# Causal ALiBi attention with a parallel top-2 mixture of experts

A Trainium2 kernel in Tile, and a series of changes to it. Each change is traced through the code, then its result is given.

The test shape has B = 4, S = 1024, E = 512, 8 experts and NF = 3, so there are 16 units of four heads, NG = 12 groups per unit and NBLK = 39 expert blocks. A first phase normalises x, computes gate logits and runs `largest` for unit 0, which finds row minima of the biased scores on VectorE and row sums by `Exp` on ScalarE. The units loop then runs `scores` and `values` for unit n, `largest` for unit n + 1 and the query/key pieces of unit n + 2 from `todo`, while `Work` spreads routing, experts and the final projection over 192 steps. TensorE writes tiles of six `s` slots and two `o` slots in PSUM, and weights, the gate's aside, arrive by DMAs issued on `nc.sync`. Every tile in SBUF or PSUM takes a slot of its tag at its first write and gives it up after its last accessor, and semaphores order engines that share a tile.

## The inputs

The reference program's inputs, by name, type and shape:

~~~text
L0_attn_x: float32 [4, 1024, 512]
L0_attn_Wq: float32 [512, 512]
L0_attn_bq: float32 [512]
L0_attn_Wk: float32 [512, 512]
L0_attn_bk: float32 [512]
L0_attn_Wv: float32 [512, 512]
L0_attn_bv: float32 [512]
L0_attn_Wo: float32 [512, 512]
L0_attn_bo: float32 [512]
L0_ffn_gate_w: float32 [8, 512]
L0_ffn_w1: float32 [8, 704, 512]
L0_ffn_w2: float32 [8, 512, 352]
~~~

## The kernel

This version passes the check below.

~~~python
import math
from contextlib import ExitStack
import concourse.bass as bass
import concourse.tile as tile
from concourse import mybir
from concourse.masks import make_identity
from concourse._compat import with_exitstack
F32 = mybir.dt.float32
BF16 = mybir.dt.bfloat16
U32 = mybir.dt.uint32
AF = mybir.ActivationFunctionType
ALU = mybir.AluOpType
PSUM = bass.MemoryType.PSUM
P = 128
EPS = 1e-5
MASKED = 1e30
HUGE = 3e38
def alibi_slopes(n):
    start = 2 ** (-(2 ** (-(math.log2(n) - 3))))
    return [start * start**i for i in range(n)]
@with_exitstack
def kernel_body(
    ctx: ExitStack,
    tc: tile.TileContext,
    x: bass.AP,
    wqT: bass.AP,
    bq: bass.AP,
    wkT: bass.AP,
    bk: bass.AP,
    wvT: bass.AP,
    bv: bass.AP,
    woT: bass.AP,
    bo: bass.AP,
    gateT: bass.AP,
    w1T: bass.AP,
    w2T: bass.AP,
    out: bass.AP,
    B: int,
):
    nc = tc.nc
    T, E = x.shape
    S = T // B
    H = 16
    D = E // H
    HC = P // D
    NC = E // P
    NT = T // P
    ST = S // P
    QB = 512
    NQ = S // QB
    QT = QB // P
    NE = gateT.shape[1]
    FI = w2T.shape[1]
    slopes = alibi_slopes(H)
    const = ctx.enter_context(tc.tile_pool(name="const", bufs=1))
    dram = ctx.enter_context(tc.tile_pool(name="dram", bufs=1, space=bass.MemoryType.DRAM))
    LG = 4
    xn_d = [dram.tile([P, NC, LG * P], F32, name=f"xn_d{g}") for g in range(NT // LG)]
    xr_d = dram.tile([T, E], F32, name="xr_d")
    o_d = [dram.tile([P, NC, QB], F32, name=f"o_d{g}") for g in range(NT // QT)]
    ident = const.tile([P, P], F32, tag="ident", name="ident")
    identb = const.tile([P, P], BF16, tag="identb", name="identb")
    TOP = 2
    BLK = 256
    BT = BLK // P
    NBLK = (T * TOP - NE) // BLK + NE
    ys_d = dram.tile([NBLK * BLK, E], F32, name="ys_d")
    slot = const.tile([P, TOP, NT], U32, tag="slot", name="slot")
    share = const.tile([P, NT, TOP], F32, tag="share", name="share")
    token = const.tile([P, NBLK * BT], U32, tag="token", name="token")
    eid = const.tile([P, NBLK], U32, tag="eid", name="eid")
    ident = const.tile([P, P], F32, tag="ident", name="ident")
    identb = const.tile([P, P], BF16, tag="identb", name="identb")
    make_identity(nc, ident)
    nc.vector.tensor_copy(identb, ident)
    bq_sb = const.tile([P, NC], F32, tag="bq", name="bq_sb")
    bk_sb = const.tile([P, NC], F32, tag="bk", name="bk_sb")
    nc.scalar.dma_start(bq_sb, bq.rearrange("(c p) -> p c", p=P))
    nc.scalar.dma_start(bk_sb, bk.rearrange("(c p) -> p c", p=P))
    bv_sb = const.tile([P, E], F32, tag="bv", name="bv_sb")
    bo_sb = const.tile([P, E], F32, tag="bo", name="bo_sb")
    nc.scalar.dma_start(bv_sb, bv.partition_broadcast(P))
    nc.scalar.dma_start(bo_sb, bo.partition_broadcast(P))
    qscale = const.tile([P, NC], F32, tag="qscale", name="qscale")
    for h in range(H):
        p0 = (h % HC) * D
        nc.gpsimd.memset(
            qscale[p0 : p0 + D, h // HC : h // HC + 1], -1.0 / (math.sqrt(D) * slopes[h])
        )
    with ExitStack() as actx:
        wp = actx.enter_context(tc.tile_pool(name="wp", bufs=1))
        qkv = actx.enter_context(tc.tile_pool(name="qkv", bufs=1))
        sp = actx.enter_context(tc.tile_pool(name="sp", bufs=2))
        ps_s = actx.enter_context(tc.tile_pool(name="ps_s", bufs=6, space=PSUM))
        ps_o = actx.enter_context(tc.tile_pool(name="ps_o", bufs=2, space=PSUM))
        rel = wp.tile([P, S], F32, tag="rel", name="rel")
        nc.gpsimd.iota(
            rel,
            pattern=[[-1, S]],
            base=S - P,
            channel_multiplier=1,
            allow_small_or_imprecise_dtypes=True,
        )
        nc.gpsimd.affine_select(
            out=rel,
            in_=rel,
            compare_op=ALU.is_ge,
            fill=MASKED,
            base=S - P,
            pattern=[[-1, S]],
            channel_multiplier=1,
        )
        NK = ST
        place = wp.tile([P, NK], F32, tag="place", name="place")
        nc.gpsimd.iota(
            place,
            pattern=[[P, NK]],
            base=-(S - QB),
            channel_multiplier=1,
            allow_small_or_imprecise_dtypes=True,
        )
        slope_sb = wp.tile([P, H], F32, tag="slope", name="slope_sb")
        kbias = wp.tile([P, H, NK], F32, tag="kbias", name="kbias")
        for h in range(H):
            nc.gpsimd.memset(slope_sb[:, h : h + 1], slopes[h])
            nc.gpsimd.tensor_scalar(kbias[:, h, :], place, slopes[h], None, ALU.mult)
        qplace = wp.tile([P, QT, HC], F32, tag="qplace", name="qplace")
        nc.gpsimd.iota(
            qplace,
            pattern=[[P, QT], [0, HC]],
            base=0,
            channel_multiplier=1,
            allow_small_or_imprecise_dtypes=True,
        )
        quarter = wp.tile([P, P], BF16, tag="quarter", name="quarter")
        nc.gpsimd.memset(quarter, 1.0)
        ones_b = wp.tile([P, P], BF16, tag="ones_b", name="ones_b")
        nc.gpsimd.memset(ones_b, 1.0)
        for h in range(HC):
            r = slice(h * D, (h + 1) * D)
            for base, sign in ((3 * D, 1), (-3 * D + D - 1, -1)):
                nc.gpsimd.affine_select(
                    out=quarter[r],
                    in_=quarter[r],
                    compare_op=ALU.is_ge,
                    fill=0.0,
                    base=base,
                    pattern=[[sign, P]],
                    channel_multiplier=-sign * D,
                )
            nc.gpsimd.memset(quarter[h * D : h * D + 3, :], 0.0)
        INV = 3 + P // D
        pick_inv = wp.tile([P, D], BF16, tag="pick_inv", name="pick_inv")
        for h in range(HC):
            nc.gpsimd.memset(pick_inv[h * D : (h + 1) * D, :], 1.0)
            nc.gpsimd.memset(pick_inv[h * D : h * D + INV, :], 0.0)
        terms = []
        for k in range(2):
            t3 = wp.tile([P, QT, HC, D], BF16, tag=f"terms{k}", name=f"terms{k}")
            nc.gpsimd.memset(t3, 0.0)
            for r in range(1, P // D):
                nc.gpsimd.memset(t3[: r * D, :, :, 3 + r : 4 + r], MASKED)
            terms.append(t3)
        wv_sb = wp.tile([P, NC, E], F32, tag="wv", name="wv_sb")
        wo_sb = wp.tile([P, NC, E], F32, tag="wo", name="wo_sb")
        def load_wide():
            nc.sync.dma_start(wv_sb, wvT.rearrange("(i p) o -> p i o", p=P))
            nc.sync.dma_start(wo_sb, woT.rearrange("(i p) o -> p i o", p=P))
        units = [(b, c) for b in range(B) for c in range(NC)]
        xnT, qs, ks, vs, oTs, mTs = {}, {}, {}, {}, {}, {}
        lctx = ExitStack()
        ln = lctx.enter_context(tc.tile_pool(name="ln", bufs=2))
        def once(name, shape, dtype=F32):
            return ln.tile(shape, dtype, tag=name, name=name, bufs=1)
        eps = once("eps", [P, 1])
        nc.gpsimd.memset(eps, EPS)
        gate_sb = once("gate", [P, NC, NE])
        nc.scalar.dma_start(gate_sb, gateT.rearrange("(c p) n -> p c n", p=P))
        iota_row = once("iota_row", [P, P])
        nc.gpsimd.iota(
            iota_row, pattern=[[1, P]], base=0, channel_multiplier=0, allow_small_or_imprecise_dtypes=True
        )
        iota_col = once("iota_col", [P, 1])
        nc.gpsimd.iota(
            iota_col, pattern=[[0, 1]], base=0, channel_multiplier=1, allow_small_or_imprecise_dtypes=True
        )
        top = once("top", [P, NT, 8])
        idx = once("idx", [P, NT, 8], U32)
        xgs, rstds, xTs, lgTs = {}, {}, {}, {}
        def load_group(g):
            if g < NT // LG:
                for t in range(g * LG, (g + 1) * LG):
                    xgs[t] = ln.tile([P, E], F32, tag="xg", name=f"xg{t}", bufs=2 * LG + 1)
                    nc.sync.dma_start(xgs[t], x[t * P : (t + 1) * P, :])
        def norm_rows(g):
            mv = ln.tile([P, LG, 2], F32, tag="mv", name=f"mv{g}")
            for n in range(LG):
                stats = ln.tile([P, 6], F32, tag="stats", name=f"stats{g}_{n}")
                nc.vector.bn_stats(stats, xgs[g * LG + n])
                nc.vector.bn_aggr(mv[:, n, :], stats)
            rstd = ln.tile([P, LG, 1], F32, tag="rstd", name=f"rstd{g}")
            nc.scalar.activation(rstd, mv[:, :, 1:2], AF.Sqrt, bias=eps)
            nc.vector.reciprocal(rstd, rstd)
            for n in range(LG):
                xg = xgs[g * LG + n]
                eng = nc.vector if g < NQ else nc.gpsimd
                eng.tensor_scalar(
                    xg, xg, mv[:, n, 0:1], rstd[:, n, :], ALU.subtract, ALU.mult
                )
        def norm_turn(g):
            b, s = g // NQ, g % NQ
            if b == 0:
                xT = qkv.tile([P, NC, QB], F32, tag="xnT", name=f"xnT_{b}_{s}", bufs=2)
                xnT[b, s] = xT
            else:
                xT = ln.tile([P, NC, QB], F32, tag="xT", name=f"xT{g}", bufs=1)
            xTs[g] = xT
            for n in range(LG):
                t = g * LG + n
                xg = xgs.pop(t)
                ptr = ps_s.tile([P, NC, P], F32, tag="s", name=f"ptr{t}")
                for c in range(NC):
                    nc.tensor.transpose(ptr[:, c, :], xg[:, c * P : (c + 1) * P], ident)
                nc.scalar.copy(xT[:, :, n * P : (n + 1) * P], ptr)
                nc.sync.dma_start(xr_d[t * P : (t + 1) * P, :], xg)
            load_group(g + 2)
        def norm_gate(g):
            xT = xTs.pop(g)
            plg = ps_s.tile([NE, LG * P], F32, tag="s", name=f"plg{g}")
            for c in range(NC):
                nc.tensor.matmul(
                    plg, lhsT=gate_sb[:, c, :], rhs=xT[:, c, :], start=(c == 0), stop=(c == NC - 1)
                )
            if g >= NQ:
                nc.sync.dma_start(xn_d[g], xT)
            lgT = ln.tile([NE, LG * P], F32, tag="lgT", name=f"lgT{g}", bufs=1)
            nc.scalar.copy(lgT, plg)
            lgTs[g] = lgT
        def norm_top(g):
            lgT = lgTs.pop(g)
            plt = ps_s.tile([P, LG, NE], F32, tag="s", name=f"plt{g}")
            for n in range(LG):
                nc.tensor.transpose(plt[:, n, :], lgT[:, n * P : (n + 1) * P], ident[:NE, :NE])
            logits = ln.tile([P, LG, NE], F32, tag="logits", name=f"logits{g}")
            nc.vector.tensor_copy(logits, plt)
            for n in range(LG):
                t = g * LG + n
                nc.vector.max(top[:, t, :], logits[:, n, :])
                nc.vector.max_index(idx[:, t, :], top[:, t, :], logits[:, n, :])
        def route():
            idf = once("idf", [P, NT, 2])
            nc.vector.tensor_copy(idf, idx[:, :, 0:2])
            iota = once("iota", [P, NE])
            nc.gpsimd.iota(
                iota, pattern=[[1, NE]], base=0, channel_multiplier=0, allow_small_or_imprecise_dtypes=True
            )
            ex = once("ex", [P, NT, 1])
            nc.vector.tensor_tensor(ex, top[:, :, 1:2], top[:, :, 0:1], ALU.subtract)
            nc.scalar.activation(ex, ex, AF.Exp)
            nc.vector.tensor_scalar(share[:, :, 0:1], ex, 1.0, None, ALU.add)
            nc.vector.reciprocal(share[:, :, 0:1], share[:, :, 0:1])
            nc.vector.tensor_tensor(share[:, :, 1:2], share[:, :, 0:1], ex, ALU.mult)
            picks = [once(f"pick{j}", [P, NE, NT]) for j in range(TOP)]
            for j in range(TOP):
                nc.vector.tensor_tensor(
                    picks[j],
                    iota.unsqueeze(2).to_broadcast([P, NE, NT]),
                    idf[:, :, j].unsqueeze(1).to_broadcast([P, NE, NT]),
                    ALU.is_equal,
                )
            picked = once("picked", [P, NE, NT], BF16)
            nc.vector.tensor_tensor(picked, picks[0], picks[1], ALU.add)
            before = once("before", [P, P], BF16)
            nc.gpsimd.memset(before, 1.0)
            nc.gpsimd.affine_select(
                out=before,
                in_=before,
                compare_op=ALU.is_gt,
                fill=0.0,
                base=0,
                pattern=[[1, P]],
                channel_multiplier=-1,
            )
            every = once("every", [P, P], BF16)
            nc.gpsimd.memset(every, 1.0)
            pcnt = ps_s.tile([P, 2, NE * NT], F32, tag="s", name="pcnt")
            for k, w in enumerate((before, every)):
                nc.tensor.matmul(
                    pcnt[:, k, :],
                    lhsT=w,
                    rhs=picked.rearrange("p e t -> p (e t)"),
                    start=True,
                    stop=True,
                )
            counts = once("counts", [P, 2, NE, NT])
            nc.vector.tensor_copy(counts.rearrange("p k e t -> p k (e t)"), pcnt)
            in_tile = counts[:, 1]
            yield
            def prefix(src, n, name):
                d, k = 1, 0
                while d < n:
                    dst = once(f"{name}{k % 2}", list(src.shape))
                    nc.vector.tensor_copy(dst[..., :d], src[..., :d])
                    nc.vector.tensor_tensor(dst[..., d:], src[..., d:], src[..., : n - d], ALU.add)
                    src, d, k = dst, 2 * d, k + 1
                return src
            upto = prefix(in_tile, NT, "upto")
            yield
            count = upto[:, :, NT - 1]
            NB = T // BLK
            steps = once("steps", [P, NB])
            nc.gpsimd.iota(
                steps, pattern=[[BLK, NB]], base=0, channel_multiplier=0, allow_small_or_imprecise_dtypes=True
            )
            more = once("more", [P, NE, NB])
            nc.vector.tensor_tensor(
                more,
                count.unsqueeze(2).to_broadcast([P, NE, NB]),
                steps.unsqueeze(1).to_broadcast([P, NE, NB]),
                ALU.is_gt,
            )
            blocks = once("blocks", [P, NE])
            nc.vector.tensor_reduce(blocks, more, mybir.AxisListType.X, ALU.add)
            ends = prefix(blocks, NE, "ends")
            first = once("first", [P, NE])
            nc.vector.tensor_tensor(first, ends, blocks, ALU.subtract)
            nc.vector.tensor_scalar(first, first, float(BLK), None, ALU.mult)
            rank = once("rank", [P, NE, NT])
            nc.vector.tensor_tensor(
                rank, counts[:, 0], upto, ALU.add
            )
            nc.vector.tensor_tensor(rank, rank, in_tile, ALU.subtract)
            nc.vector.tensor_tensor(
                rank, rank, first.unsqueeze(2).to_broadcast([P, NE, NT]), ALU.add
            )
            yield
            slotf = once("slotf", [P, TOP, NT])
            for j in range(TOP):
                nc.vector.tensor_tensor(picks[j], picks[j], rank, ALU.mult)
                nc.vector.tensor_reduce(
                    slotf[:, j, :], picks[j].rearrange("p e t -> p t e"), mybir.AxisListType.X, ALU.add
                )
            nc.vector.tensor_copy(slot, slotf)
            bnum = once("bnum", [P, NBLK])
            nc.gpsimd.iota(
                bnum, pattern=[[1, NBLK]], base=0, channel_multiplier=0, allow_small_or_imprecise_dtypes=True
            )
            over = once("over", [P, NBLK, NE])
            nc.vector.tensor_tensor(
                over,
                bnum.unsqueeze(2).to_broadcast([P, NBLK, NE]),
                ends.unsqueeze(1).to_broadcast([P, NBLK, NE]),
                ALU.is_ge,
            )
            nc.vector.tensor_reduce(bnum, over, mybir.AxisListType.X, ALU.add)
            nc.vector.tensor_scalar(eid, bnum, float(NE - 1), None, ALU.min)
            yield
            COLS = NBLK * BT
            part = once("part", [P, 2, TOP, NT], U32)
            nc.vector.tensor_scalar(part[:, 0], slot, 7, None, ALU.logical_shift_right)
            nc.vector.tensor_scalar(part[:, 1], slot, P - 1, None, ALU.bitwise_and)
            partf = once("partf", [P, 2, TOP, NT])
            nc.vector.tensor_copy(partf, part)
            table = once("table", [P, 2, COLS])
            nc.vector.memset(table, 0.0)
            CH = 4
            for t0 in range(0, NT, CH):
                ts = slice(t0, t0 + CH)
                place_ = ln.tile([P, TOP, CH, P], BF16, tag="xg", name=f"place_{t0}", bufs=2 * LG + 1)
                for k in range(TOP * CH):
                    j, t = k // CH, t0 + k % CH
                    nc.gpsimd.tensor_scalar(
                        place_[:, j, k % CH, :],
                        iota_row,
                        partf[:, 1, j, t : t + 1],
                        None,
                        ALU.is_equal,
                    )
                col = ln.tile([P, TOP, CH, COLS], BF16, tag="col", name=f"col{t0}", bufs=1)
                nc.vector.tensor_tensor(
                    col,
                    iota_row[:, :COLS].unsqueeze(1).unsqueeze(1).to_broadcast([P, TOP, CH, COLS]),
                    partf[:, 0, :, ts].unsqueeze(3).to_broadcast([P, TOP, CH, COLS]),
                    ALU.is_equal,
                )
                both = ln.tile([P, TOP, CH, 2, COLS], BF16, tag="both", name=f"both{t0}")
                nc.vector.tensor_scalar(both[:, :, :, 0, :], col, iota_col, None, ALU.mult)
                nc.vector.tensor_tensor(
                    both[:, :, :, 1, :],
                    col,
                    iota_row[:, ts]
                    .unsqueeze(1)
                    .unsqueeze(3)
                    .to_broadcast([P, TOP, CH, COLS]),
                    ALU.mult,
                )
                ps = ps_s.tile([P, 2 * COLS], F32, tag="s", name=f"ptab{t0}")
                for k in range(TOP * CH):
                    nc.tensor.matmul(
                        ps,
                        lhsT=place_[:, k // CH, k % CH, :],
                        rhs=both[:, k // CH, k % CH].rearrange("p v c -> p (v c)"),
                        start=(k == 0),
                        stop=(k == TOP * CH - 1),
                    )
                nc.vector.tensor_tensor(
                    table, table, ps.rearrange("p (v c) -> p v c", v=2), ALU.add
                )
                yield
            nc.vector.scalar_tensor_tensor(
                token, table[:, 1, :], float(P), table[:, 0, :], ALU.mult, ALU.add
            )
        def load_x(b):
            for s in range(NQ):
                t = qkv.tile([P, NC, QB], F32, tag="xnT", name=f"xnT_{b}_{s}", bufs=2)
                nc.sync.dma_start(t, xn_d[b * NQ + s])
                xnT[b, s] = t
        def qk_pieces(b, c):
            cols = slice(c * P, (c + 1) * P)
            if c == 0 and b > 0:
                load_x(b)
            ws = {}
            for name, w in (("q", wqT), ("k", wkT)):
                t = wp.tile([P, NC, P], F32, tag="wqk", name=f"w{name}_{b}_{c}", bufs=3)
                nc.sync.dma_start(t, w[:, cols].rearrange("(i p) o -> p i o", p=P))
                ws[name] = t
            def piece(which, s):
                ps = ps_s.tile([P, QB], F32, tag="s", name=f"p{which}_{b}_{c}_{s}")
                for i in range(NC):
                    nc.tensor.matmul(
                        ps,
                        lhsT=ws[which][:, i, :],
                        rhs=xnT[b, s][:, i, :],
                        start=(i == 0),
                        stop=(i == NC - 1),
                    )
                dst = qkv.tile([P, QB], F32, tag=which, name=f"{which}_{b}_{c}_{s}", bufs=5)
                if which == "q":
                    nc.vector.tensor_scalar(
                        dst, ps, bq_sb[:, c : c + 1], qscale[:, c : c + 1], ALU.add, ALU.mult
                    )
                    qs[b, c, s] = dst
                else:
                    nc.scalar.activation(dst, ps, AF.Identity, bias=bk_sb[:, c : c + 1])
                    ks[b, c, s] = dst
            return [lambda w=w, s=s: piece(w, s) for s in range(NQ) for w in "qk"]
        def v_pieces(b):
            def piece(t):
                ps = ps_s.tile([P, E], F32, tag="s", name=f"pv_{b}_{t}")
                for i in range(NC):
                    nc.tensor.matmul(
                        ps,
                        lhsT=xnT[b, t // QT][:, i, (t % QT) * P : (t % QT + 1) * P],
                        rhs=wv_sb[:, i, :],
                        start=(i == 0),
                        stop=(i == NC - 1),
                    )
                v = qkv.tile([P, E], F32, tag="v", name=f"v_{b}_{t}", bufs=12)
                nc.vector.tensor_tensor(v, ps, bv_sb, ALU.add)
                vs[b, t] = v
            return [lambda t=t: piece(t) for t in range(ST)]
        FCH = [(f, min(P, FI - f)) for f in range(0, FI, P)]
        NF = len(FCH)
        w1r = w1T.rearrange("n (c p) (g f) -> n p c g f", p=P, g=2)
        def expert_pieces():
            es, w1s, w2s, rows, xsT, acts = {}, {}, {}, {}, {}, {}
            def load_w1(k, f):
                if k == NBLK:
                    return
                if k not in es:
                    es[k] = nc.sync.value_load(eid[0:1, k : k + 1], min_val=0, max_val=NE - 1)
                f0, m = FCH[f]
                w = phase["ex"].tile([P, NC, 2, P], F32, tag="w1", name=f"w1_{k}_{f}", bufs=3)
                for c in range(NC):
                    nc.sync.dma_start(
                        w[:, c, :, :m],
                        w1r[bass.ds(es[k], 1), :, c, :, f0 : f0 + m].rearrange("o p g f -> p (o g) f"),
                    )
                w1s[k, f] = w
            def load_w2(k):
                if k == NBLK:
                    return
                for f, (f0, m) in enumerate(FCH):
                    w = phase["ex"].tile([P, E], F32, tag="w2", name=f"w2_{k}_{f}", bufs=4)
                    nc.sync.dma_start(
                        w[:m, :],
                        w2T[bass.ds(es[k], 1), f0 : f0 + m, :].rearrange("o p e -> p (o e)"),
                    )
                    w2s[k, f] = w
            def load_rows(k):
                if k == NBLK:
                    return
                for n in range(BT):
                    r = phase["ex"].tile([P, E], F32, tag="xs", name=f"xs_{k}_{n}", bufs=4)
                    i = k * BT + n
                    nc.gpsimd.indirect_dma_start(
                        out=r[:, :],
                        out_offset=None,
                        in_=xr_d[:, :],
                        in_offset=bass.IndirectOffsetOnAxis(ap=token[:, i : i + 1], axis=0),
                    )
                    rows[k, n] = r
            def turn(k):
                if k == NBLK:
                    return
                xsT[k] = phase["ex"].tile([P, NC, BLK], F32, tag="xsT", name=f"xsT_{k}", bufs=2)
                for n in range(BT):
                    ps = ps_s.tile([P, NC, P], F32, tag="s", name=f"pxs_{k}_{n}")
                    r = rows.pop((k, n))
                    for c in range(NC):
                        nc.tensor.transpose(ps[:, c, :], r[:, c * P : (c + 1) * P], ident)
                    nc.vector.tensor_copy(xsT[k][:, :, n * P : (n + 1) * P], ps)
            def up(k, f):
                f0, m = FCH[f]
                if f == 0:
                    acts[k] = phase["ex"].tile([P, NF, BLK], F32, tag="act", name=f"act_{k}", bufs=2)
                w = w1s.pop((k, f))
                ps = ps_s.tile([P, 2, BLK], F32, tag="s", name=f"pgu_{k}_{f}")
                for gu in range(2):
                    for c in range(NC):
                        nc.tensor.matmul(
                            ps[:m, gu, :],
                            lhsT=w[:, c, gu, :m],
                            rhs=xsT[k][:, c, :],
                            start=(c == 0),
                            stop=(c == NC - 1),
                        )
                th = phase["ex"].tile([P, BLK], F32, tag="th", name=f"th_{k}_{f}", bufs=2)
                nc.scalar.activation(th[:m, :], ps[:m, 0, :], AF.Tanh, scale=0.5)
                nc.vector.scalar_tensor_tensor(
                    th[:m, :], th[:m, :], 1.0, ps[:m, 0, :], ALU.add, ALU.mult
                )
                nc.vector.scalar_tensor_tensor(
                    acts[k][:m, f, :], th[:m, :], 0.5, ps[:m, 1, :], ALU.mult, ALU.mult
                )
                load_w1(k + 1, f)
            def down(k, n):
                y = ps_s.tile([P, E], F32, tag="s", name=f"ye_{k}_{n}")
                for f, (_, m) in enumerate(FCH):
                    nc.tensor.matmul(
                        y,
                        lhsT=acts[k][:m, f, n * P : (n + 1) * P],
                        rhs=w2s[k, f][:m, :],
                        start=(f == 0),
                        stop=(f == NF - 1),
                    )
                r = phase["ex"].tile([P, E], F32, tag="ye", name=f"yr_{k}_{n}", bufs=2)
                nc.vector.tensor_copy(r, y)
                r0 = k * BLK + n * P
                nc.sync.dma_start(ys_d[r0 : r0 + P, :], r)
                if n == BT - 1:
                    load_w2(k + 1)
            def begin():
                for f in range(NF):
                    load_w1(0, f)
                load_w2(0)
                load_rows(0)
                turn(0)
                load_rows(1)
            def next_rows(k):
                turn(k + 1)
                load_rows(k + 2) if k + 2 <= NBLK else None
            pieces = [begin]
            for k in range(NBLK + 1):
                for i in range(NF):
                    if k < NBLK:
                        pieces.append(lambda k=k, i=i: up(k, i))
                    if k > 0 and i < BT:
                        pieces.append(lambda k=k, i=i: down(k - 1, i))
                if k < NBLK:
                    pieces.append(lambda k=k: next_rows(k))
            return pieces
        def final_pieces(b):
            held = {}
            def load(i):
                t = b * ST + i
                xr = phase["fin"].tile([P, E], F32, tag="xr" if b < B - 1 else "held", name=f"xr{t}", bufs=4 if b < B - 1 else ST)
                nc.sync.dma_start(xr, x[t * P : (t + 1) * P, :])
                o = None
                if b < B - 1:
                    o = phase["fin"].tile([P, NC, P], F32, tag="ot", name=f"ot{t}", bufs=4)
                    cols = slice((i % QT) * P, (i % QT + 1) * P)
                    nc.sync.dma_start(o, o_d[b * NQ + i // QT][:, :, cols])
                gs = []
                for j in range(TOP):
                    g = phase["fin"].tile([P, E], F32, tag="g", name=f"g{t}_{j}", bufs=8)
                    nc.gpsimd.indirect_dma_start(
                        out=g[:, :],
                        out_offset=None,
                        in_=ys_d[:, :],
                        in_offset=bass.IndirectOffsetOnAxis(ap=slot[:, j, t : t + 1], axis=0),
                    )
                    gs.append(g)
                held[i] = xr, o, gs
            def project(t, xr, lhsTs):
                y = ps_s.tile([P, E], F32, tag="s", name=f"y{t}")
                for c in range(NC):
                    nc.tensor.matmul(
                        y, lhsT=lhsTs[c], rhs=wo_sb[:, c, :], start=(c == 0), stop=(c == NC - 1)
                    )
                nc.vector.tensor_tensor(xr, y, xr, ALU.add)
                nc.sync.dma_start(out[t * P : (t + 1) * P, :], xr)
            def piece(i):
                t = b * ST + i
                xr, o, gs = held[i]
                nc.gpsimd.tensor_tensor(xr, xr, bo_sb, ALU.add)
                for j in range(TOP):
                    nc.vector.scalar_tensor_tensor(
                        xr, gs[j], share[:, t, j : j + 1], xr, ALU.mult, ALU.add
                    )
                if o is not None:
                    project(t, xr, [o[:, c, :] for c in range(NC)])
            def rest(i):
                cols = slice((i % QT) * P, (i % QT + 1) * P)
                project(
                    b * ST + i, held[i][0], [oTs[b, c, i // QT][:, cols] for c in range(NC)]
                )
            return load, piece, rest
        M_GROUPS = [
            (s, i, k0)
            for s in range(NQ)
            for i in range(s * QT, (s + 1) * QT)
            for k0 in range(0, (i + 1) * P, QB)
        ]
        S_GROUPS = [(s, j) for s in range(NQ) for j in range((s + 1) * QT)]
        leasts = {}
        zs = {}
        def largest(b, c, g):
            s, i, k0 = M_GROUPS[g]
            L = (i + 1) * P
            n = min(QB, L - k0)
            pss = []
            for h in range(HC):
                r = slice(h * D, (h + 1) * D)
                ps = ps_s.tile([P, QB], F32, tag="s", name=f"m_{b}_{c}_{g}_{h}")
                nc.tensor.matmul(
                    ps[:, :n],
                    lhsT=qs[b, c, s][r, (i % QT) * P : (i % QT + 1) * P],
                    rhs=ks[b, c, k0 // QB][r, :n],
                    start=True,
                    stop=True,
                )
                pss.append(ps)
            if k0 == 0 and i % QT == 0:
                leasts[s] = (
                    sp.tile([P, NQ, QT, HC], F32, tag="least", name=f"l_{b}_{c}_{s}"),
                    sp.tile([P, QT, HC], F32, tag="total", name=f"total_{b}_{c}_{s}"),
                )
            lt, total = leasts[s]
            for h in range(HC):
                if k0 == 0:
                    zs[h] = sp.tile([P, S], F32, tag="z", name=f"z_{b}_{c}_{i}_{h}", bufs=6)
                nc.vector.tensor_tensor_reduce(
                    out=zs[h][:, k0 : k0 + n],
                    in0=pss[h][:, :n],
                    in1=rel[:, S - L + k0 : S - L + k0 + n],
                    scale=1.0,
                    scalar=HUGE if k0 == 0 else lt[:, k0 // QB - 1, i % QT, h : h + 1],
                    op0=ALU.add,
                    op1=ALU.min,
                    accum_out=lt[:, k0 // QB, i % QT, h : h + 1],
                )
            if k0 + n < L:
                return
            top = sp.tile([P, HC], F32, tag="top", name=f"top_{b}_{c}_{i}", bufs=3)
            nc.vector.tensor_tensor(
                top, lt[:, k0 // QB, i % QT, :], slope_sb[:, c * HC : (c + 1) * HC], ALU.mult
            )
            for h in range(HC):
                nc.scalar.activation(
                    zs[h][:, :L],
                    zs[h][:, :L],
                    AF.Exp,
                    bias=top[:, h : h + 1],
                    scale=-slopes[c * HC + h],
                    accum_out=total[:, i % QT, h : h + 1],
                )
            if i % QT == QT - 1:
                later.append([2, lambda: finish_largest(b, c, s)])
                later.append([4, lambda: turn_largest(b, c, s)])
        later = []
        def run_later():
            for e in list(later):
                e[0] -= 1
                if e[0] == 0:
                    later.remove(e)
                    e[1]()
        def split(f, t3, k0):
            for k in range(3):
                nc.vector.tensor_copy(t3[:, :, :, k0 + k], f)
                if k < 2:
                    nc.vector.tensor_tensor(f, f, t3[:, :, :, k0 + k], ALU.subtract)
        def finish_largest(b, c, s):
            lt, total = leasts.pop(s)
            t3 = terms[s % 2]
            f = sp.tile([P, QT, HC], F32, tag="f", name=f"f_{b}_{c}_{s}")
            nc.vector.tensor_tensor(f, qplace, lt[:, s], ALU.subtract)
            split(f, t3, 0)
            r = sp.tile([P, QT, HC], F32, tag="f", name=f"r_{b}_{c}_{s}")
            nc.vector.reciprocal(r, total)
            split(r, t3, INV)
        def turn_largest(b, c, s):
            t3 = terms[s % 2]
            pt = ps_s.tile([P, QT, P], BF16, tag="s", name=f"pt_{b}_{c}_{s}")
            for i in range(QT):
                nc.tensor.transpose(
                    pt[:, i, :], t3[:, i].rearrange("p h d -> p (h d)"), identb
                )
            mT = sp.tile([P, QT, P], BF16, tag="mT", name=f"mT_{b}_{c}_{s}", bufs=3)
            nc.vector.tensor_copy(mT, pt)
            mTs[b, c, s] = mT.rearrange("p i q -> p (i q)")
        probs = {}
        def scores(b, c, g):
            s, j = S_GROUPS[g]
            q0 = max(j * P - s * QB, 0)
            n = QB - q0
            pss = []
            for h in range(HC):
                r = slice(h * D, (h + 1) * D)
                ps = ps_s.tile([P, QB], F32, tag="s", name=f"s_{b}_{c}_{g}_{h}")
                nc.tensor.matmul(
                    ps[:, :n],
                    lhsT=ks[b, c, j // QT][r, (j % QT) * P : (j % QT + 1) * P],
                    rhs=qs[b, c, s][r, q0:],
                    start=True,
                    stop=False,
                )
                pss.append(ps)
            diagonal = j * P >= s * QB
            for h in range(HC):
                if diagonal:
                    nc.tensor.matmul(
                        pss[h][:, :P],
                        lhsT=quarter[h * D : h * D + 7, :],
                        rhs=mTs[b, c, s][h * D : h * D + 7, q0 : q0 + P],
                        start=False,
                        stop=False,
                    )
            for h in range(HC):
                nc.tensor.matmul(
                    pss[h][:, :n],
                    lhsT=ones_b[h * D : h * D + 3, :],
                    rhs=mTs[b, c, s][h * D : h * D + 3, q0:],
                    start=False,
                    stop=True,
                )
            prs = []
            for h in range(HC):
                hh = c * HC + h
                pr = sp.tile([P, QB], F32, tag="pr", name=f"pr_{b}_{c}_{g}_{h}", bufs=8)
                d = j + (NK - QT) - s * QT
                nc.scalar.activation(
                    pr[:, :n],
                    pss[h][:, :n],
                    AF.Exp,
                    bias=kbias[:, hh, d : d + 1],
                    scale=-slopes[hh],
                )
                if diagonal:
                    nc.gpsimd.affine_select(
                        out=pr[:, :P],
                        in_=pr[:, :P],
                        compare_op=ALU.is_ge,
                        fill=0.0,
                        base=0,
                        pattern=[[1, P]],
                        channel_multiplier=-1,
                    )
                prs.append(pr)
            probs[b, c, g] = prs
        def spread_inverse(b, c, s):
            ps = ps_s.tile([P, QB], F32, tag="s", name=f"pi_{b}_{c}_{s}")
            for h in range(HC):
                r = slice(h * D, h * D + INV + 3)
                nc.tensor.matmul(
                    ps[h * D : (h + 1) * D, :],
                    lhsT=pick_inv[r, :],
                    rhs=mTs[b, c, s][r, :],
                    start=True,
                    stop=True,
                    skip_group_check=True,
                )
            inv = sp.tile([P, QB], F32, tag="inv", name=f"inv_{b}_{c}_{s}", bufs=1)
            nc.vector.tensor_copy(inv, ps)
            return inv
        def values(b, c, g):
            s, j = S_GROUPS[g]
            q0 = max(j * P - s * QB, 0)
            n = QB - q0
            prs = probs.pop((b, c, g))
            if j == 0:
                oTs[b, c, s] = ps_o.tile([P, QB], F32, tag="o", name=f"o_{b}_{c}_{s}")
            o = oTs[b, c, s]
            last = j == (s + 1) * QT - 1
            if last:
                inv = spread_inverse(b, c, s)
            for h in range(HC):
                col = c * P + h * D
                nc.tensor.matmul(
                    o[h * D : (h + 1) * D, q0:],
                    lhsT=vs[b, j][:, col : col + D],
                    rhs=prs[h][:, :n],
                    start=(j == 0),
                    stop=last,
                    skip_group_check=True,
                )
            if last:
                oT = sp.tile([P, QB], F32, tag="oT", name=f"oT_{b}_{c}_{s}", bufs=NC * NQ)
                nc.vector.tensor_tensor(oT, o, inv, ALU.mult)
                if b == B - 1:
                    oTs[b, c, s] = oT
                else:
                    nc.sync.dma_start(o_d[b * NQ + s][:, c, :], oT)
        NG = len(S_GROUPS)
        assert NG == len(M_GROUPS)
        load_group(0)
        load_group(1)
        first = qk_pieces(*units[0])
        vp = v_pieces(0)
        load_wide()
        norm_rows(0)
        norm_turn(0)
        norm_rows(1)
        first[0]()
        first[1]()
        norm_turn(1)
        norm_gate(0)
        norm_rows(2)
        first[2]()
        first[3]()
        norm_top(0)
        norm_gate(1)
        todo = vp[:QT] + qk_pieces(*units[1])
        late_v = vp[QT:]
        todo.pop(0)()
        norm_top(1)
        for g in range(NG):
            largest(*units[0], g)
            run_later()
            k = NQ + g // 2
            if g % 2 == 0:
                if k > NQ:
                    norm_top(k - 1)
                norm_turn(k)
            else:
                if k + 1 < NT // LG:
                    norm_rows(k + 1)
                norm_gate(k)
            if todo and (g % 2 or len(todo) > (NG - g) // 2):
                todo.pop(0)()
        norm_top(NT // LG - 1)
        for piece in todo:
            piece()
        def route_pieces():
            stages = route()
            return [lambda: next(stages, None) for _ in range(4 + NT // 4 + 1)]
        def final_all():
            ops = [final_pieces(b) for b in range(B)]
            order = [(ops[b], i) for b in range(B) for i in range(ST)]
            ahead = 3
            res = [lambda: [ops_[0](i) for ops_, i in order[:ahead]]]
            for k, (ops_, i) in enumerate(order):
                def one(k=k, ops_=ops_, i=i):
                    if k + ahead < len(order):
                        nxt, ni = order[k + ahead]
                        nxt[0](ni)
                    ops_[1](i)
                res.append(one)
            return res, ops[B - 1][2]
        class Work:
            def __init__(self, lo, hi, pieces):
                self.lo, self.hi, self.pieces, self.n, self.done = lo, hi, pieces, len(pieces), 0
            def run(self, step):
                if self.lo <= step:
                    want = min(self.n, self.n * (step + 1 - self.lo) // (self.hi - self.lo))
                    while self.done < want:
                        self.pieces[self.done]()
                        self.done += 1
        LAST = len(units) * NG
        MOE = (7, 160)
        phase = {}
        def begin_experts():
            lctx.close()
            phase["ctx"] = ExitStack()
            phase["ex"] = phase["ctx"].enter_context(tc.tile_pool(name="ex", bufs=2))
        def begin_final():
            phase["ctx"].close()
            phase["fin"] = actx.enter_context(tc.tile_pool(name="fin", bufs=2))
        finals, rest = final_all()
        works = [
            Work(0, MOE[0], route_pieces()),
            Work(MOE[0], MOE[1], [begin_experts] + expert_pieces()),
            Work(MOE[1], LAST - 2, [begin_final] + finals),
            Work(LAST - 4, LAST, [lambda i=i: rest(i) for i in range(QT)]),
        ]
        behind = None
        for n, (b, c) in enumerate(units):
            todo = late_v
            late_v = []
            if n + 2 < len(units):
                todo += qk_pieces(*units[n + 2])
            if c == NC - 1 and b + 1 < B:
                vp = v_pieces(b + 1)
                todo += vp[:QT]
                late_v = vp[QT:]
            pieces = len(todo)
            for g in range(NG):
                scores(b, c, g)
                if behind is not None:
                    values(*behind)
                behind = (b, c, g)
                if n + 1 < len(units):
                    largest(*units[n + 1], g)
                run_later()
                take = (g + 1) * pieces // NG - g * pieces // NG
                for _ in range(take):
                    todo.pop(0)()
                for work in works:
                    work.run(n * NG + g)
        values(*behind)
        for i in range(QT, ST):
            rest(i)
def kernel(**inputs):
    import numpy as _np
    import concourse.bacc as _bacc
    import concourse.tile as _tile
    from concourse import mybir as _mybir
    from concourse.bass_utils import run_bass_kernel_spmd as _run
    x = _np.asarray(inputs["L0_attn_x"])
    B, S, E = x.shape
    def turned(name):
        a = _np.asarray(inputs[name])
        return _np.ascontiguousarray(_np.swapaxes(a, -1, -2))
    laid = {
        "x": _np.ascontiguousarray(x.reshape(B * S, E)),
        "wqT": turned("L0_attn_Wq"),
        "bq": _np.ascontiguousarray(inputs["L0_attn_bq"]),
        "wkT": turned("L0_attn_Wk"),
        "bk": _np.ascontiguousarray(inputs["L0_attn_bk"]),
        "wvT": turned("L0_attn_Wv"),
        "bv": _np.ascontiguousarray(inputs["L0_attn_bv"]),
        "woT": turned("L0_attn_Wo"),
        "bo": _np.ascontiguousarray(inputs["L0_attn_bo"]),
        "gateT": turned("L0_ffn_gate_w"),
        "w1T": turned("L0_ffn_w1"),
        "w2T": turned("L0_ffn_w2"),
    }
    nc = _bacc.Bacc("TRN2", target_bir_lowering=False, num_devices=1)
    arrays, args = {}, []
    for name, a in laid.items():
        arrays[f"in_{name}"] = a
        args.append(
            nc.dram_tensor(f"in_{name}", a.shape, _mybir.dt.from_np(a.dtype), kind="ExternalInput").ap()
        )
    args.append(nc.dram_tensor("out_0", (B * S, E), F32, kind="ExternalOutput").ap())
    with _tile.TileContext(nc) as tc:
        kernel_body(tc, *args, B=B)
    r = _run(nc, [arrays], core_ids=[0])
    return r.results[0]["out_0"].reshape(B, S, E)
~~~

## The check

Each version is built for the chip and then run in the instruction-level simulator with its race detector on. The run must end, and the outputs must be finite and agree with the reference within bounds. A version can fail by a data race (a PSUM bank conflict among them), a semaphore race, a deadlock, NaN or inf, wrong values, a read of memory that it has not written, or a refusal by the build. The simulator fills memory that was never written with NaN and refuses most reads of bytes that still belong to an earlier tile. Tile gives a tile its slot at its first write; tiles of one tag take their slots in the order in which the code first writes them, while other ready work may be reordered; a deadlock over slots is found when the kernel is built.

## Change 1, to the kernel above

~~~diff
--- before.py
+++ after.py
@@ -71,6 +71,8 @@
     eid = const.tile([P, NBLK], U32, tag="eid", name="eid")
     ident = const.tile([P, P], F32, tag="ident", name="ident")
     identb = const.tile([P, P], BF16, tag="identb", name="identb")
+    eps = const.tile([P, 1], F32, tag="eps", name="eps")
+    nc.gpsimd.memset(eps, EPS)
     make_identity(nc, ident)
     nc.vector.tensor_copy(identb, ident)
     bq_sb = const.tile([P, NC], F32, tag="bq", name="bq_sb")
@@ -172,8 +174,6 @@
         ln = lctx.enter_context(tc.tile_pool(name="ln", bufs=2))
         def once(name, shape, dtype=F32):
             return ln.tile(shape, dtype, tag=name, name=name, bufs=1)
-        eps = once("eps", [P, 1])
-        nc.gpsimd.memset(eps, EPS)
         gate_sb = once("gate", [P, NC, NE])
         nc.scalar.dma_start(gate_sb, gateT.rearrange("(c p) n -> p c n", p=P))
         iota_row = once("iota_row", [P, P])
@@ -367,15 +367,12 @@
             for t0 in range(0, NT, CH):
                 ts = slice(t0, t0 + CH)
                 place_ = ln.tile([P, TOP, CH, P], BF16, tag="xg", name=f"place_{t0}", bufs=2 * LG + 1)
-                for k in range(TOP * CH):
-                    j, t = k // CH, t0 + k % CH
-                    nc.gpsimd.tensor_scalar(
-                        place_[:, j, k % CH, :],
-                        iota_row,
-                        partf[:, 1, j, t : t + 1],
-                        None,
-                        ALU.is_equal,
-                    )
+                nc.vector.tensor_tensor(
+                    place_,
+                    iota_row.unsqueeze(1).unsqueeze(1).to_broadcast([P, TOP, CH, P]),
+                    partf[:, 1, :, ts].unsqueeze(3).to_broadcast([P, TOP, CH, P]),
+                    ALU.is_equal,
+                )
                 col = ln.tile([P, TOP, CH, COLS], BF16, tag="col", name=f"col{t0}", bufs=1)
                 nc.vector.tensor_tensor(
                     col,
@@ -600,10 +597,12 @@
                     )
                 nc.vector.tensor_tensor(xr, y, xr, ALU.add)
                 nc.sync.dma_start(out[t * P : (t + 1) * P, :], xr)
+            def bias(i):
+                xr = held[i][0]
+                nc.gpsimd.tensor_tensor(xr, xr, bo_sb, ALU.add)
             def piece(i):
                 t = b * ST + i
                 xr, o, gs = held[i]
-                nc.gpsimd.tensor_tensor(xr, xr, bo_sb, ALU.add)
                 for j in range(TOP):
                     nc.vector.scalar_tensor_tensor(
                         xr, gs[j], share[:, t, j : j + 1], xr, ALU.mult, ALU.add
@@ -615,7 +614,7 @@
                 project(
                     b * ST + i, held[i][0], [oTs[b, c, i // QT][:, cols] for c in range(NC)]
                 )
-            return load, piece, rest
+            return load, piece, rest, bias
         M_GROUPS = [
             (s, i, k0)
             for s in range(NQ)
@@ -666,19 +665,25 @@
             nc.vector.tensor_tensor(
                 top, lt[:, k0 // QB, i % QT, :], slope_sb[:, c * HC : (c + 1) * HC], ALU.mult
             )
-            for h in range(HC):
-                nc.scalar.activation(
-                    zs[h][:, :L],
-                    zs[h][:, :L],
-                    AF.Exp,
-                    bias=top[:, h : h + 1],
-                    scale=-slopes[c * HC + h],
-                    accum_out=total[:, i % QT, h : h + 1],
-                )
+            z = dict(zs)
+            def sums():
+                for h in range(HC):
+                    nc.scalar.activation(
+                        z[h][:, :L],
+                        z[h][:, :L],
+                        AF.Exp,
+                        bias=top[:, h : h + 1],
+                        scale=-slopes[c * HC + h],
+                        accum_out=total[:, i % QT, h : h + 1],
+                    )
+            late_sums.append(sums)
             if i % QT == QT - 1:
-                later.append([2, lambda: finish_largest(b, c, s)])
-                later.append([4, lambda: turn_largest(b, c, s)])
-        later = []
+                later.append([3, lambda: finish_largest(b, c, s)])
+                later.append([5, lambda: turn_largest(b, c, s)])
+        later, late_sums = [], []
+        def run_sums():
+            while late_sums:
+                late_sums.pop(0)()
         def run_later():
             for e in list(later):
                 e[0] -= 1
@@ -813,6 +818,7 @@
                     nc.sync.dma_start(o_d[b * NQ + s][:, c, :], oT)
         NG = len(S_GROUPS)
         assert NG == len(M_GROUPS)
+        actx.enter_context(tc.manual_schedule(engines=None))
         load_group(0)
         load_group(1)
         first = qk_pieces(*units[0])
@@ -835,6 +841,7 @@
         todo.pop(0)()
         norm_top(1)
         for g in range(NG):
+            run_sums()
             largest(*units[0], g)
             run_later()
             k = NQ + g // 2
@@ -858,12 +865,19 @@
             ops = [final_pieces(b) for b in range(B)]
             order = [(ops[b], i) for b in range(B) for i in range(ST)]
             ahead = 3
-            res = [lambda: [ops_[0](i) for ops_, i in order[:ahead]]]
+            def prime():
+                for ops_, i in order[:ahead]:
+                    ops_[0](i)
+                order[0][0][3](order[0][1])
+            res = [prime]
             for k, (ops_, i) in enumerate(order):
                 def one(k=k, ops_=ops_, i=i):
                     if k + ahead < len(order):
                         nxt, ni = order[k + ahead]
                         nxt[0](ni)
+                    if k + 1 < len(order):
+                        nxt, ni = order[k + 1]
+                        nxt[3](ni)
                     ops_[1](i)
                 res.append(one)
             return res, ops[B - 1][2]
@@ -897,15 +911,16 @@
         for n, (b, c) in enumerate(units):
             todo = late_v
             late_v = []
-            if n + 2 < len(units):
-                todo += qk_pieces(*units[n + 2])
             if c == NC - 1 and b + 1 < B:
                 vp = v_pieces(b + 1)
                 todo += vp[:QT]
                 late_v = vp[QT:]
+            if n + 2 < len(units):
+                todo += qk_pieces(*units[n + 2])
             pieces = len(todo)
             for g in range(NG):
                 scores(b, c, g)
+                run_sums()
                 if behind is not None:
                     values(*behind)
                 behind = (b, c, g)
~~~

The change fixes instruction order with `manual_schedule`, defers the row-sum `Exp` into `sums`, delays `finish_largest` and `turn_largest`, queues value pieces before query/key pieces, and moves `eps`, the `place_` comparison and the `bo_sb` addition. Two things are to be checked: whether every `sums` precedes the `finish_largest` that reads its `total`, and whether each `q` and `k` slot's last reader is issued before its next write.

`largest` appends `sums` at a row tile's last chunk, and at `i % QT == QT - 1` it also appends `[3, lambda: finish_largest(b, c, s)]`. The `run_later()` of that iteration takes the count to 2. The next iteration calls `run_sums()`, then `run_later()` takes the count to 1, and the iteration after that runs `finish_largest`. Both loops call `run_sums()` in every iteration, and a row ending at g = 11 is served at g = 0 and 1 of the next loop. Its `turn_largest` runs at g = 3 there, ahead of `scores` at g = 4, which first reads that `mT`. Every `Exp` that writes `total` is therefore issued before `reciprocal(r, total)`.

`q` and `k` have 5 slots, and units n and n + 1 hold four. Unit n + 2's `s = 0` tile takes the one last read at g = 11 of the previous loop. Its `s = 1` tile takes that of unit n's `s = 0` tile, last read by `scores` at g = 3 for `q` and g = 7 for `k`. Four pieces pop these writes at g = 8 and 11. Eight, value pieces first, pop them at g = 10 and 11. Each write follows its slot's last reader.

Verdict: it passes the check.

Result: the version passed the check.

## Change 2, to the kernel above

~~~diff
--- before.py
+++ after.py
@@ -600,10 +600,12 @@
                     )
                 nc.vector.tensor_tensor(xr, y, xr, ALU.add)
                 nc.sync.dma_start(out[t * P : (t + 1) * P, :], xr)
+            def bias(i):
+                xr = held[i][0]
+                nc.gpsimd.tensor_tensor(xr, xr, bo_sb, ALU.add)
             def piece(i):
                 t = b * ST + i
                 xr, o, gs = held[i]
-                nc.gpsimd.tensor_tensor(xr, xr, bo_sb, ALU.add)
                 for j in range(TOP):
                     nc.vector.scalar_tensor_tensor(
                         xr, gs[j], share[:, t, j : j + 1], xr, ALU.mult, ALU.add
@@ -615,7 +617,7 @@
                 project(
                     b * ST + i, held[i][0], [oTs[b, c, i // QT][:, cols] for c in range(NC)]
                 )
-            return load, piece, rest
+            return load, piece, rest, bias
         M_GROUPS = [
             (s, i, k0)
             for s in range(NQ)
~~~

The change takes the `bo_sb` addition out of `piece`, puts it in a new function `bias`, and returns `bias` as a fourth element of the tuple from `final_pieces`. Two things are to be checked: whether `final_all` still picks the intended functions from the longer tuple by index, and whether `bo_sb` is added exactly once to every `xr` before `project` stores it.

`final_pieces` now ends with `return load, piece, rest, bias`, so indices 0, 1 and 2 still mean `load`, `piece` and `rest`. `final_all` uses `ops_[0](i)` and `nxt[0](ni)` for the loads, `ops_[1](i)` for the pieces and `ops[B - 1][2]` for `rest`. The three intended functions are still picked.

`bo_sb` is filled by one DMA from `bo`, and its only reader was the `nc.gpsimd.tensor_tensor` in `piece`. That line now stands in `bias`, index 3. No line takes index 3, and no line calls `bias`, so for the 32 row tiles the count of additions is 0 instead of 1. `xr` starts as x, receives two expert rows weighted by `share`, and in `project` receives `y`. That matmul starts with `start=(c == 0)` and sums only `wo_sb` products, so `bo` enters nowhere else.

Apart from that addition, all tiles are written and ordered as before the diff, so the run ends with finite numbers. Every row stored to `out`, whether through `piece` or `rest`, lacks the output bias, and all 4096 rows differ from the reference by `bo`.

Verdict: it gives wrong values.

Result: the version gave wrong values.

~~~text
output 0 (4, 1024, 512): relative error 8.351e-02 (under 2e-2 is asked for); farthest at (2, 703, 473): 0.8561445474624634 for 1.175950527191162
~~~

## Change 3, on top of change 1

~~~diff
--- before.py
+++ after.py
@@ -841,7 +841,6 @@
         todo.pop(0)()
         norm_top(1)
         for g in range(NG):
-            run_sums()
             largest(*units[0], g)
             run_later()
             k = NQ + g // 2
@@ -911,12 +910,12 @@
         for n, (b, c) in enumerate(units):
             todo = late_v
             late_v = []
+            if n + 2 < len(units):
+                todo += qk_pieces(*units[n + 2])
             if c == NC - 1 and b + 1 < B:
                 vp = v_pieces(b + 1)
                 todo += vp[:QT]
                 late_v = vp[QT:]
-            if n + 2 < len(units):
-                todo += qk_pieces(*units[n + 2])
             pieces = len(todo)
             for g in range(NG):
                 scores(b, c, g)
~~~

The change removes `run_sums()` from the loop that runs `largest` for the first unit and queues query/key pieces ahead of those of `vp[:QT]` in `todo`. Two things are to be checked: whether each `k` tile is written after the last `scores` reading its slot's earlier tile, and whether the first unit's `sums` are issued before `finish_largest` reads `total` and `z` slots are reused.

`k` has 5 slots. At `n = 3`, `todo` holds four query/key pieces ahead of four value pieces, and eight over 12 groups pop the `s = 1` key piece at g = 5. `scores` at g = 6 and 7 has yet to read that slot's earlier tile. This is a fault, but it lies in the units loop, after the first-unit loop.

In the first-unit loop nothing calls `run_sums()` now; its first call follows `scores` in the units loop. `z` has 6 slots and each row tile takes four. At g = 0 four are taken, at g = 1 two more, and the third reduce of g = 1 finds all six held for an `Exp` not yet issued. VectorE stops there. On ScalarE those `Exp` stand behind the `AF.Sqrt` of `norm_rows(3)`, called at g = 1. That reads `mv`, which `bn_aggr` writes on VectorE behind the stopped reduce. `manual_schedule` holds both engines to the order written, so the circle is closed. `finish_largest` at g = 5, which would read `total` ahead of its `sums`, is never reached.

Verdict: it deadlocks.

Result: the version deadlocked.

~~~text
DeadlockException: Deadlock detected!
Tile z_0_0_1_2_541 (needed by I-542, InstCustomDveAnt from kernel.py::652) is waiting for a slot of tag 'z' of pool 'sp' (bufs=6); all of that tag's slots are held by z_0_0_0_0_475, z_0_0_0_1_477, z_0_0_0_2_479, z_0_0_0_3_481, z_0_0_1_0_537, z_0_0_1_1_539.
Tile m_0_0_2_2_586 (needed by I-587, InstMatmult from kernel.py::635) is waiting for a slot of tag 's' of pool 'ps_s' (bufs=6); all of that tag's slots are held by m_0_0_1_2_533, m_0_0_1_3_535, m_0_0_2_0_582, m_0_0_2_1_584, plg2_567, pv_0_2_575.
If the tiles on a line above must be live at the same time, raise bufs= for their tag or give some of them another tag.
  line 970, in kernel: with _tile.TileContext(nc) as tc:
~~~
